# A change to a kernel

A Trainium2 kernel in Tile for eight cores. Each change is traced through the code before it is run; then its result is given, and at the end why.

## The inputs

From the reference program:

~~~python
kernel_name = 'mk_seq_preln_d1_jaxref_r8_f59ed2'
_drawn_inputs = setup_float32
def setup_float32(seed: int=0):
    np.random.seed(seed)
    _w = jnp.asarray
    def _L0_attn_setup():
        import jax, jax.numpy as jnp
        import numpy as np
        NUM_HEADS = 16
        def _stablemax3_s(x):
            pos = 1.0 + x * (1.0 + 0.5 * x * (1.0 + x / 3.0))
            neg = 1.0 / (1.0 - x * (1.0 - 0.5 * x * (1.0 - x / 3.0)))
            return jnp.where(x >= 0, pos, neg)
        def stablemax3(logits, axis=-1):
            logits = logits - jnp.max(logits, axis=axis, keepdims=True)
            s = _stablemax3_s(logits)
            return s / jnp.sum(s, axis=axis, keepdims=True)
        key = jax.random.key(0)
        k1, k2, k3 = jax.random.split(key, 3)
        B, S, D = (2, 256, 128)
        x = jax.random.normal(k1, (B, S, D), dtype=jnp.float32)
        w_qkv = jax.random.normal(k2, (3 * D, D), dtype=jnp.float32) * 0.02
        w_out = jax.random.normal(k3, (D, D), dtype=jnp.float32) * 0.02
        b_out = jnp.zeros((D,), dtype=jnp.float32)
        return {'x': x, 'w_qkv': w_qkv, 'w_out': w_out, 'b_out': b_out}
    _L0_attn_in = _L0_attn_setup()
    def _L0_ffn_setup():
        import jax, jax.numpy as jnp
        import numpy as np
        B, S, D, F, E, K = (4, 256, 128, 512, 4, 2)
        key = jax.random.key(0)
        k = jax.random.split(key, 6)
        x = jax.random.normal(k[0], (B, S, D), jnp.float32)
        router_w = jax.random.normal(k[1], (D, E), jnp.float32) * D ** (-0.5)
        router_b = jnp.zeros((E,), jnp.float32)
        w1 = jax.random.normal(k[2], (E, D, F), jnp.float32) * 0.02
        w3 = jax.random.normal(k[3], (E, D, F), jnp.float32) * 0.02
        w2 = jax.random.normal(k[4], (E, F, D), jnp.float32) * 0.02
        return {'x': x, 'router_w': router_w, 'router_b': router_b, 'w1': w1, 'w3': w3, 'w2': w2}
    _L0_ffn_in = _L0_ffn_setup()
    _d = {'L0_attn_x': _L0_attn_in['x'], 'L0_attn_w_qkv': _L0_attn_in['w_qkv'], 'L0_attn_w_out': _L0_attn_in['w_out'], 'L0_attn_b_out': _L0_attn_in['b_out'], 'L0_ffn_router_w': _L0_ffn_in['router_w'], 'L0_ffn_router_b': _L0_ffn_in['router_b'], 'L0_ffn_w1': _L0_ffn_in['w1'], 'L0_ffn_w3': _L0_ffn_in['w3'], 'L0_ffn_w2': _L0_ffn_in['w2']}
    _x0 = _d['L0_attn_x']
    _d['L0_attn_x'] = jax.random.normal(jax.random.fold_in(jax.random.key(0), 1), (32, 256, 128), dtype=_x0.dtype)
    del _x0
    return _d
def setup_float32(seed=0):
    import zlib
    import numpy as np
    out = dict(_drawn_inputs(seed))
    spreads = {'L0_attn_b_out': (0.0, 0.1), 'L0_ffn_router_b': (0.0, 0.8)}
    factors = {'L0_attn_w_qkv': 8.0,
     'L0_attn_w_out': 8.0,
     'L0_ffn_router_w': 8.0,
     'L0_ffn_w1': 6.373,
     'L0_ffn_w3': 6.343,
     'L0_ffn_w2': 6.352}
    for name, (base, spread) in spreads.items():
        noise = np.random.default_rng([zlib.crc32(name.encode()), seed]).standard_normal(out[name].shape)
        drawn = base * np.exp(spread * noise) if base else spread * noise
        out[name] = jnp.asarray(drawn.astype(out[name].dtype))
    for name, factor in factors.items():
        out[name] = (out[name] * factor).astype(out[name].dtype)
    return out
def setup_inputs():
    return {k: jnp.asarray(v).astype(jnp.bfloat16) for k, v in setup_float32(0).items()}
~~~

## The kernel

This version passes the check below. Lines that stand in the diff are not repeated here, as marked.

~~~python
# ... lines 1 to 3 stand in the diff
from concourse.masks import make_identity
# ... lines 5 to 25 stand in the diff
        pb = st.enter_context(tc.psum_pool(name="pbig", bufs=1))
        pm = st.enter_context(tc.psum_pool(name="pmisc", bufs=1))
        V, S, P, G = nc.vector, nc.scalar, nc.tensor, nc.gpsimd
        every = [cp.tile([128, 8, 256], BF, name=f"every{b}") for b in range(NB)]
        cc = st.enter_context(
# ... lines 31 to 275 stand in the diff
                cc.wait_inc(sems[b], inc, acquire=[every[b][:]])
# ... lines 277 to 288 stand in the diff
~~~

## The check

Each version is built for the chip and then run in the instruction-level simulator with its race detector on. The run must end, and the outputs must be finite and agree with the reference within bounds. A version can fail by a data race, a semaphore race, a deadlock, NaN or inf, wrong values, a read of memory that it has not written, or a refusal by the build. The simulator fills memory that was never written with NaN and refuses most reads of bytes that still belong to an earlier tile. Tile gives a tile its slot at its first write; tiles of one tag take their slots in the order in which the code first writes them, while other ready work may be reordered; a deadlock over slots is found when the kernel is built.

## Change 1, to the kernel above

~~~diff
--- before.py
+++ after.py
@@ -1,3 +1,4 @@
+from contextlib import ExitStack
 import concourse.bass as bass
 import concourse.tile as tile
 from concourse import mybir
@@ -5,21 +6,26 @@
 A = mybir.AluOpType
 F = mybir.ActivationFunctionType
 AX = mybir.AxisListType
+ET = mybir.EngineType
 BF = mybir.dt.bfloat16
+F16 = mybir.dt.float16
 F32 = mybir.dt.float32
+I32 = mybir.dt.int32
 EPS = 1e-5
 SCALE = 8.0 ** -0.5
 ROOT = 0.5960716379833215
 QC = 3.0 + 0.75 * ROOT * ROOT
+SH_HI = 1.595703125
+SH_LO = 1.0 + ROOT - SH_HI
 NB = 4
 GROUP = 2
+NT = GROUP * 256
 def input_shard_spec():
     return {"L0_attn_x": (("core_a", "core_b", "hbm"), None, None)}
 def kernel(tc, ins, outs):
     nc = tc.nc
     x_d = ins["L0_attn_x"]
     out_d = outs[0]
-    from contextlib import ExitStack
     with ExitStack() as st:
         cp = st.enter_context(tc.sbuf_pool(name="const", bufs=1))
         wp = st.enter_context(tc.sbuf_pool(name="work", bufs=2))
@@ -31,245 +37,320 @@
             tc.collective(replica_groups=[list(range(8))], shared_outs=[e[:] for e in every], sems=NB)
         )
         sems = cc.sems
+        xs = [cp.tile([128, 2, 128], BF, name=f"x{b}") for b in range(NB)]
+        wqkv = cp.tile([128, 3, 128], BF, name="wqkv")
+        wo = cp.tile([128, 128], BF, name="wo")
+        bo = cp.tile([1, 128], BF, name="bo")
+        rw = cp.tile([128, 4], BF, name="rw")
+        rb = cp.tile([1, 4], BF, name="rb")
+        w1 = cp.tile([128, 4, 512], BF, name="w1")
+        w3 = cp.tile([128, 4, 512], BF, name="w3")
+        w2 = cp.tile([128, 16, 128], BF, name="w2")
+        def loadx(b):
+            nc.sync.dma_start(out=xs[b][:], in_=x_d[b].rearrange("(p c) d -> p c d", c=2))
+        loadx(0)
+        nc.sync.dma_start(out=wqkv[:], in_=ins["L0_attn_w_qkv"].rearrange("(k r) d -> r k d", k=3))
+        for b in range(1, NB):
+            loadx(b)
+        nc.sync.dma_start(out=wo[:], in_=ins["L0_attn_w_out"][:, :])
+        nc.sync.dma_start(out=bo[:], in_=ins["L0_attn_b_out"][None, :])
+        nc.sync.dma_start(out=rw[:], in_=ins["L0_ffn_router_w"][:, :])
+        nc.sync.dma_start(out=rb[:], in_=ins["L0_ffn_router_b"][None, :])
+        nc.sync.dma_start(out=w1[:], in_=ins["L0_ffn_w1"].rearrange("e d f -> d e f"))
+        nc.sync.dma_start(out=w3[:], in_=ins["L0_ffn_w3"].rearrange("e d f -> d e f"))
+        nc.sync.dma_start(out=w2[:], in_=ins["L0_ffn_w2"].rearrange("e (c f) d -> f (e c) d", f=128))
+        st.enter_context(tc.manual_schedule(engines={ET.DVE, ET.Activation}))
         S.preload_act_table_set("natural_log_exp_and_others")
-        xs = []
-        for b in range(NB):
-            t = cp.tile([128, 2, 128], BF, name=f"x{b}")
-            nc.sync.dma_start(out=t[:], in_=x_d[b].rearrange("(p c) d -> p c d", c=2))
-            xs.append(t)
-        wqkv = cp.tile([128, 3, 128], BF, name="wqkv")
-        S.dma_start(out=wqkv[:], in_=ins["L0_attn_w_qkv"].rearrange("(k r) d -> r k d", k=3))
-        wo = cp.tile([128, 128], BF, name="wo")
-        S.dma_start(out=wo[:], in_=ins["L0_attn_w_out"][:, :])
-        bo = cp.tile([1, 128], BF, name="bo")
-        S.dma_start(out=bo[:], in_=ins["L0_attn_b_out"][None, :])
-        rw = cp.tile([128, 4], BF, name="rw")
-        S.dma_start(out=rw[:], in_=ins["L0_ffn_router_w"][:, :])
-        rb = cp.tile([1, 4], BF, name="rb")
-        S.dma_start(out=rb[:], in_=ins["L0_ffn_router_b"][None, :])
-        w1 = cp.tile([128, 4, 512], BF, name="w1")
-        nc.sync.dma_start(out=w1[:], in_=ins["L0_ffn_w1"].rearrange("e d f -> d e f"))
-        w3 = cp.tile([128, 4, 512], BF, name="w3")
-        nc.sync.dma_start(out=w3[:], in_=ins["L0_ffn_w3"].rearrange("e d f -> d e f"))
-        w2 = cp.tile([128, 16, 128], BF, name="w2")
-        nc.sync.dma_start(out=w2[:], in_=ins["L0_ffn_w2"].rearrange("e (c f) d -> f (e c) d", f=128))
         ident = cp.tile([128, 128], BF, name="ident")
         make_identity(nc, ident[:])
+        ident16 = cp.tile([128, 128], F16, name="ident16")
+        V.tensor_copy(ident16[:], ident[:])
         ones = cp.tile([1, 128], BF, name="ones")
         V.memset(ones[:], 1.0)
-        masks = cp.tile([128, 4], F32, name="masks")
-        V.tensor_reduce(out=masks[:], in_=ident[:].rearrange("p (g j e) -> p j g e", g=4, j=4), axis=AX.XY, op=A.add)
-        sel4 = cp.tile([128, 4], F32, name="sel4")
-        V.tensor_reduce(
-            out=sel4[:], in_=ident[:].rearrange("p (g u r j) -> p j g u r", g=4, u=4, r=2, j=4)[:, :, :, 0, :], axis=AX.XY, op=A.add
-        )
-        sel = cp.tile([128, 4, 128], BF, name="sel")
-        V.tensor_copy(sel[:], sel4[:].unsqueeze(2).to_broadcast([128, 4, 128]))
-        mms = [cp.tile([128, 2, 4, 32], BF, name=f"mm{i}") for i in range(2)]
-        for m in mms:
-            G.memset(m[:], 0.0)
-        vaugs = [cp.tile([128, 2, 16, 9], BF, name=f"vaug{i}") for i in range(2)]
-        for v in vaugs:
-            G.memset(v[:], 1.0)
-        tie = cp.tile([128, 4, 4], F32, name="tie")
-        V.memset(tie[:], 0.0)
-        for e in range(1, 4):
-            V.memset(tie[:, e, 0:e], 1.0)
         epst = cp.tile([128, 1], F32, name="epst")
         V.memset(epst[:], EPS)
         sqb = cp.tile([128, 1], F32, name="sqb")
         V.memset(sqb[:], -1.5 * ROOT)
-        qcb = cp.tile([128, 1], F32, name="qcb")
+        masks = cp.tile([128, 4], F32, name="masks")
+        sel6 = cp.tile([128, 4], F32, name="sel6")
+        selc = cp.tile([128, 4], F32, name="selc")
+        sel = cp.tile([128, 4, 128], F16, name="sel")
+        mms = [cp.tile([128, 2, 4, 32], F16, name=f"mm{i}") for i in range(2)]
+        for m in mms:
+            G.memset(m[:], 0.0)
+            G.memset(m[:, :, :, 4:6], 1.0)
+        vaugs = [cp.tile([128, 2, 16, 9], F16, name=f"vaug{i}") for i in range(NB)]
+        for v in vaugs:
+            G.memset(v[:], 1.0)
+        tie = cp.tile([128, GROUP * 2, 4, 4], F32, name="tie")
+        G.memset(tie[:], 0.0)
+        for e in range(1, 4):
+            G.memset(tie[:, :, e, 0:e], 1.0)
         wT = cp.tile([128, 4, 128], BF, name="wT")
-        wps = pm.tile([128, 4, 128], BF, name="wps", tag="misc", bufs=1)
-        for k in range(3):
-            P.transpose(wps[:, k, :], wqkv[:, k, :], ident[:])
-        P.transpose(wps[:, 3, :], wo[:], ident[:])
-        V.tensor_copy(wT[:], wps[:])
-        def layernorm(src_ps, dst, tagn):
-            mv = wp.tile([128, 2, 2], F32, name="mv", tag=tagn + "mv")
+        def misc(shape, dt, name):
+            return pm.tile(shape, dt, name=name, tag="misc", bufs=1)
+        def consts():
+            V.tensor_reduce(out=masks[:], in_=ident[:].rearrange("p (g j e) -> p j g e", g=4, j=4), axis=AX.XY, op=A.add)
+            V.tensor_scalar(out=masks[:], in0=masks[:], scalar1=-SCALE, scalar2=None, op0=A.mult)
+            iv = ident[:].rearrange("p (g r) -> p r g", g=4)
+            V.tensor_reduce(out=sel6[:], in_=iv[:, 0:4, :], axis=AX.X, op=A.add)
+            V.tensor_reduce(out=selc[:, 0:2], in_=iv[:, 4:6, :], axis=AX.X, op=A.add)
+            V.tensor_scalar(out=selc[:, 2:3], in0=selc[:, 0:1], scalar1=SH_HI, scalar2=None, op0=A.mult)
+            V.scalar_tensor_tensor(out=selc[:, 3:4], in0=selc[:, 1:2], scalar=SH_LO, in1=selc[:, 2:3], op0=A.mult, op1=A.add)
+            V.tensor_scalar(out=sel6[:], in0=sel6[:], scalar1=selc[:, 3:4], scalar2=None, op0=A.add)
+            V.tensor_copy(sel[:], sel6[:].unsqueeze(2).to_broadcast([128, 4, 128]))
+        def weights_T():
+            wps = misc([128, 4, 128], BF, "wps")
+            for k in range(3):
+                P.transpose(wps[:, k, :], wqkv[:, k, :], ident[:])
+            S.copy(wT[:, 0:3], wps[:, 0:3])
+        def wo_T():
+            wps = misc([128, 128], BF, "wps2")
+            P.transpose(wps[:], wo[:], ident[:])
+            S.copy(wT[:, 3], wps[:])
+        mvs1 = cp.tile([128, NB, 2, 2], F32, name="mvs1")
+        rs1 = cp.tile([128, NB, 2], F32, name="rs1")
+        def stats(src, mv):
+            st6 = wp.tile([128, 2, 6], F32, name="st6", bufs=3)
             for c in range(2):
-                st6 = wp.tile([128, 6], F32, name="st6", tag=tagn + "st6")
-                V.bn_stats(out=st6[:], in_=src_ps[:, c, :])
-                V.bn_aggr(out=mv[:, c, :], in_=st6[:])
-            rs = wp.tile([128, 2], F32, name="rs", tag=tagn + "rs")
-            S.activation(rs[:], mv[:, :, 1], F.Ln, bias=epst[:])
-            S.activation(rs[:], rs[:], F.Exp, scale=-0.5)
+                V.bn_stats(out=st6[:, c], in_=src[:, c, :])
             for c in range(2):
-                V.tensor_scalar(
-                    out=dst[:, c, :], in0=src_ps[:, c, :], scalar1=mv[:, c, 0:1], scalar2=rs[:, c : c + 1], op0=A.subtract, op1=A.mult
+                V.bn_aggr(out=mv[:, c, :], in_=st6[:, c])
+        def rstd_act(dst, var):
+            S.activation(dst, var, F.Ln, bias=epst[:])
+            S.activation(dst, dst, F.Exp, scale=-0.5)
+        def rstd_newton(dst, var, n):
+            ve = wp.tile([128, n], F32, name="ve", tag="nve")
+            h = wp.tile([128, n], F32, name="nh", tag="nh")
+            y2 = wp.tile([128, n], F32, name="ny2", tag="ny2")
+            V.tensor_scalar(out=ve[:], in0=var, scalar1=EPS, scalar2=None, op0=A.add)
+            V.tensor_scalar(out=h[:].bitcast(I32), in0=ve[:].bitcast(I32), scalar1=1, scalar2=None, op0=A.logical_shift_right)
+            V.tensor_scalar(out=dst.bitcast(I32), in0=h[:].bitcast(I32), scalar1=-1.0, scalar2=float(0x5F3759DF), op0=A.mult, op1=A.add)
+            for _ in range(3):
+                V.tensor_tensor(out=y2[:], in0=dst, in1=dst, op=A.mult)
+                V.scalar_tensor_tensor(out=y2[:], in0=y2[:], scalar=-0.5, in1=ve[:], op0=A.mult, op1=A.mult)
+                V.scalar_tensor_tensor(out=dst, in0=y2[:], scalar=1.5, in1=dst, op0=A.add, op1=A.mult)
+        def normalize(eng, src, dst, mv, rs):
+            for c in range(2):
+                eng.tensor_scalar(
+                    out=dst[:, c, :], in0=src[:, c, :], scalar1=mv[:, c, 0:1], scalar2=rs[:, c : c + 1], op0=A.subtract, op1=A.mult
                 )
-        def transpose2(src, dst, eng):
-            tp = pm.tile([128, 2, 128], BF, name="tp", tag="misc", bufs=1)
-            for c in range(2):
-                P.transpose(tp[:, c, :], src[:, c, :], ident[:])
-            if eng is S:
-                S.copy(dst[:], tp[:])
-            else:
-                V.tensor_copy(dst[:], tp[:])
-        qTs, kms = {}, {}
-        def pre(b):
-            xn = wp.tile([128, 2, 128], BF, name="xn")
-            layernorm(xs[b], xn, "l1")
-            xnT = wp.tile([128, 2, 128], BF, name="xnT")
-            transpose2(xn, xnT, V)
-            qk = pm.tile([128, 2, 256], F32, name="qk", tag="misc", bufs=1)
-            for k in range(2):
-                P.matmul(qk[:, k, :], lhsT=wT[:, k, :], rhs=xnT[:].rearrange("p c t -> p (c t)"), start=True, stop=True)
-            qT = wp.tile([128, 256], BF, name="qT")
-            S.copy(qT[:], qk[:, 0, :])
-            kT = wp.tile([128, 256], BF, name="kT")
-            S.mul(kT[:], qk[:, 1, :], -SCALE)
-            km = wp.tile([128, 4, 256], BF, name="km")
+        def transp(src_list, out_ps):
+            for i, s in enumerate(src_list):
+                P.transpose(out_ps[:, i, :], s, ident16[:])
+        qks, kms = {}, {}
+        def pre_stages(b, first):
+            d = {}
+            def s_norm():
+                d["xn"] = wp.tile([128, 2, 128], F16, name="xn")
+                normalize(V if first else G, xs[b], d["xn"], mvs1[:, b], rs1[:, b])
+            def s_T():
+                tp = misc([128, 2, 128], F16, "tp")
+                transp([d["xn"][:, c, :] for c in range(2)], tp)
+                d["xnT"] = wp.tile([128, 2, 128], F16, name="xnT")
+                (S.copy if first else V.tensor_copy)(d["xnT"][:], tp[:])
+            def s_qk():
+                qk = misc([128, 2, 256], F32, "qk")
+                for k in range(2):
+                    P.matmul(qk[:, k, :], lhsT=wT[:, k, :], rhs=d["xnT"][:].rearrange("p c t -> p (c t)"), start=True, stop=True)
+                qks[b] = cp.tile([128, 2, 256], F16, name=f"qk{b}")
+                S.copy(qks[b][:], qk[:])
+            def s_km():
+                kms[b] = cp.tile([128, 4, 256], F16, name=f"km{b}")
+                for j in range(4):
+                    (V if first and j % 2 == 0 else G).tensor_scalar(
+                        out=kms[b][:, j, :], in0=qks[b][:, 1, :], scalar1=masks[:, j : j + 1], scalar2=0.0, op0=A.mult, op1=A.add
+                    )
+            def s_v():
+                vps = misc([128, 2, 128], F32, "vps")
+                for c in range(2):
+                    P.matmul(vps[:, c, :], lhsT=d["xnT"][:, c, :], rhs=wT[:, 2, :], start=True, stop=True)
+                S.copy(vaugs[b][:, :, :, 0:8], vps[:].rearrange("p c (h e) -> p c h e", e=8))
+            return [s_norm, s_T, s_qk, s_km, s_v]
+        def a_half(n, sc):
+            b, g = divmod(n, 4)
+            r = slice(32 * g, 32 * g + 32)
+            a = pb.tile([128, 4, 256], F32, name="a", tag="a", bufs=1)
             for j in range(4):
-                G.tensor_scalar(out=km[:, j, :], in0=kT[:], scalar1=masks[:, j : j + 1], scalar2=0.0, op0=A.mult, op1=A.add)
-            vps = pm.tile([128, 2, 128], F32, name="vps", tag="misc", bufs=1)
-            for c in range(2):
-                P.matmul(vps[:, c, :], lhsT=xnT[:, c, :], rhs=wT[:, 2, :], start=True, stop=True)
-            va = vaugs[b % 2]
-            V.tensor_copy(va[:, :, :, 0:8], vps[:].rearrange("p c (h e) -> p c h e", e=8))
-            qTs[b], kms[b] = qT, km
-        mxs = {}
-        def amax(b):
-            qT, km = qTs[b], kms[b]
-            mx = wp.tile([128, 2, 4, 4], F32, name="mx")
-            for sc in range(2):
-                for g in range(4):
-                    r = slice(32 * g, 32 * g + 32)
-                    a = pb.tile([128, 4, 256], F32, name="a", tag="a", bufs=1)
-                    for j in range(4):
-                        P.matmul(a[:, j, :], lhsT=qT[r, sc * 128 : sc * 128 + 128], rhs=km[r, j, :], start=True, stop=True, tile_position=(32 * g, 0))
-                    V.tensor_reduce(out=mx[:, sc, g, :], in_=a[:], axis=AX.X, op=A.min, negate=True)
-            mm = mms[b % 2]
-            V.tensor_scalar(out=mm[:, :, :, 0:4], in0=mx[:], scalar1=1.0 + ROOT, scalar2=None, op0=A.add)
-            for sc in range(2):
-                V.scalar_tensor_tensor(
-                    out=mm[:, sc, :, 4:8], in0=mx[:, sc], scalar=1.0 + ROOT, in1=mm[:, sc, :, 0:4], op0=A.add, op1=A.subtract
-                )
-            mT = wp.tile([128, 256], BF, name="mT")
-            tp = pm.tile([128, 2, 128], BF, name="tp", tag="misc", bufs=1)
-            for c in range(2):
-                P.transpose(tp[:, c, :], mm[:, c].rearrange("p g r -> p (g r)"), ident[:])
-            V.tensor_copy(mT[:], tp[:].rearrange("p c t -> p (c t)"))
-            mxs[b] = mT
-        x2Ts, xgTs, oTs = {}, {}, {}
-        def attn(b):
-            qT, km, mT, va = qTs[b], kms[b], mxs[b], vaugs[b % 2]
-            pv = pm.tile([128, 2, 16, 9], F32, name="pv", tag="pv", bufs=1)
-            for g in range(4):
-                r = slice(32 * g, 32 * g + 32)
-                r8 = slice(32 * g, 32 * g + 8)
-                u = wp.tile([128, 2, 4, 256], BF, name="u")
-                for t in range(2):
-                    z = pb.tile([128, 4, 256], F32, name="z", tag="z", bufs=2)
-                    for j in range(4):
-                        P.matmul(z[:, j, :], lhsT=sel[r8, j, :], rhs=mT[r8, :], start=(j % 2 == 0), stop=False, tile_position=(32 * g, 0))
-                        P.matmul(z[:, j, :], lhsT=km[r, j, t * 128 : t * 128 + 128], rhs=qT[r, :], start=False, stop=(j % 2 == 1), tile_position=(32 * g, 0))
-                    w = wp.tile([128, 4, 256], BF, name="w", bufs=3)
-                    S.activation(w[:], z[:], F.Square, bias=sqb[:])
-                    V.scalar_tensor_tensor(
-                        out=u[:, t].rearrange("p j s -> p (j s)"), in0=w[:].rearrange("p j s -> p (j s)"), scalar=QC,
-                        in1=z[:].rearrange("p j s -> p (j s)"), op0=A.add, op1=A.mult,
-                    )
-                L = wp.tile([128, 2, 4, 256], F32, name="L")
-                S.activation(L[:], u[:], F.Ln)
-                p = wp.tile([128, 2, 4, 256], BF, name="p")
-                S.activation(p[:], L[:], F.Exp, scale=-1.0)
-                for j in range(4):
-                    h = 4 * g + j
-                    for sc in range(2):
-                        for t in range(2):
-                            first = g == 0 and j == 0 and sc == 0 and t == 0
-                            last = g == 3 and j == 3 and sc == 1 and t == 1
-                            P.matmul(pv[:, sc, h, :], lhsT=p[:, t, j, sc * 128 : sc * 128 + 128], rhs=va[:, t, h, :], start=first, stop=last)
-            rc = wp.tile([128, 2, 16], F32, name="rc")
-            V.reciprocal(rc[:], pv[:, :, :, 8])
-            o = wp.tile([128, 2, 128], BF, name="o")
-            V.tensor_tensor(
-                out=o[:].rearrange("p c (h e) -> p c h e", e=8), in0=pv[:, :, :, 0:8],
-                in1=rc[:].unsqueeze(3).to_broadcast([128, 2, 16, 8]), op=A.mult,
+                P.matmul(a[:, j, :], lhsT=qks[b][r, 0, sc * 128 : sc * 128 + 128], rhs=kms[b][r, j, :], start=True, stop=True, tile_position=(32 * g, 0))
+            V.tensor_reduce(out=mms[b % 2][:, sc, g, 0:4], in_=a[:], axis=AX.X, op=A.min, negate=True)
+        mTs = {}
+        def m_T(ns):
+            b = ns[0] // 4
+            gs = [n % 4 for n in ns]
+            tp = misc([128, 2, 128], F16, "mtp")
+            transp([mms[b % 2][:, c].rearrange("p g r -> p (g r)") for c in range(2)], tp)
+            mT = wp.tile([128, 2, 128], F16, name="mT", bufs=4)
+            lo, hi = 32 * gs[0], 32 * gs[-1] + 32
+            S.copy(mT[lo:hi], tp[lo:hi])
+            for n in ns:
+                mTs[n] = mT
+        ws, us, Ls, ps, zs, pvs = {}, {}, {}, {}, {}, {}
+        def z_sq(n, t):
+            b, g = divmod(n, 4)
+            r = slice(32 * g, 32 * g + 32)
+            r6 = slice(32 * g, 32 * g + 6)
+            z = pb.tile([128, 4, 256], F32, name="z", tag="z", bufs=2)
+            for j in range(4):
+                P.matmul(z[:, j, :], lhsT=sel[r6, j, :], rhs=mTs[n][r6].rearrange("p c s -> p (c s)"), start=(j % 2 == 0), stop=False, tile_position=(32 * g, 0))
+                P.matmul(z[:, j, :], lhsT=kms[b][r, j, t * 128 : t * 128 + 128], rhs=qks[b][r, 0, :], start=False, stop=(j % 2 == 1), tile_position=(32 * g, 0))
+            w = wp.tile([128, 4, 256], BF, name="w", bufs=3)
+            S.activation(w[:], z[:], F.Square, bias=sqb[:])
+            zs[t], ws[t] = z, w
+        def z_stt(n, t):
+            if t == 0:
+                us[n] = wp.tile([128, 2, 1024], F32, name="u")
+            V.scalar_tensor_tensor(
+                out=us[n][:, t], in0=ws[t][:].rearrange("p j s -> p (j s)"), scalar=QC,
+                in1=zs[t][:].rearrange("p j s -> p (j s)"), op0=A.add, op1=A.mult,
             )
-            oT = wp.tile([128, 2, 128], BF, name="oT", bufs=GROUP + 1)
-            transpose2(o, oT, S)
-            oTs[b] = oT
-            x2 = pm.tile([128, 2, 128], F32, name="x2", tag="misc", bufs=1)
-            resid(x2, b, True)
-            xn2 = wp.tile([128, 2, 128], BF, name="xn2")
-            layernorm(x2, xn2, "l2")
-            gb = b % GROUP
-            if gb == 0:
-                x2Ts[b // GROUP] = wp.tile([128, GROUP, 256], BF, name="x2T", bufs=2)
-                xgTs[b // GROUP] = wp.tile([128, 4, GROUP, 256], BF, name="xgT", bufs=2)
-            x2T, xgT = x2Ts[b // GROUP], xgTs[b // GROUP]
-            transpose2(xn2, x2T[:, gb].rearrange("p (c t) -> p c t", c=2), S)
-            lg = pm.tile([128, 2, 4], F32, name="lg", tag="misc", bufs=1)
-            for c in range(2):
-                P.matmul(lg[:, c, :], lhsT=x2T[:, gb, c * 128 : c * 128 + 128], rhs=rw[:], start=(c == 0), stop=False)
-                P.matmul(lg[:, c, :], lhsT=ones[:], rhs=rb[:], start=False, stop=(c == 1))
-            l = wp.tile([128, 2, 4], F32, name="l")
-            V.tensor_copy(l[:], lg[:])
-            m1 = wp.tile([128, 2], F32, name="m1")
-            V.tensor_reduce(out=m1[:], in_=l[:], axis=AX.X, op=A.max)
-            le = wp.tile([128, 2, 4], F32, name="le")
-            V.tensor_tensor(out=le[:], in0=l[:], in1=m1[:].unsqueeze(2).to_broadcast([128, 2, 4]), op=A.subtract)
-            S.activation(le[:], le[:], F.Exp)
-            dd = wp.tile([128, 2, 4, 4], F32, name="dd")
-            rk = wp.tile([128, 2, 4, 4], F32, name="rk")
-            for c in range(2):
-                V.tensor_tensor(
-                    out=dd[:, c], in0=l[:, c].unsqueeze(1).to_broadcast([128, 4, 4]),
-                    in1=l[:, c].unsqueeze(2).to_broadcast([128, 4, 4]), op=A.subtract,
-                )
-                V.scalar_tensor_tensor(out=rk[:, c], in0=dd[:, c], scalar=0.0, in1=tie[:], op0=A.is_equal, op1=A.mult)
-                V.scalar_tensor_tensor(out=rk[:, c], in0=dd[:, c], scalar=0.0, in1=rk[:, c], op0=A.is_gt, op1=A.add)
-            rank = wp.tile([128, 2, 4], F32, name="rank")
-            V.tensor_reduce(out=rank[:], in_=rk[:], axis=AX.X, op=A.add)
-            ge = wp.tile([128, 2, 4], F32, name="ge")
-            V.scalar_tensor_tensor(out=ge[:], in0=rank[:], scalar=1.5, in1=le[:], op0=A.is_lt, op1=A.mult)
-            gs = wp.tile([128, 2], F32, name="gs")
-            V.tensor_reduce(out=gs[:], in_=ge[:], axis=AX.X, op=A.add)
-            V.reciprocal(gs[:], gs[:])
-            gate = wp.tile([128, 2, 4], F32, name="gate")
-            V.tensor_tensor(out=gate[:], in0=ge[:], in1=gs[:].unsqueeze(2).to_broadcast([128, 2, 4]), op=A.mult)
-            xg = wp.tile([128, 2, 4, 128], BF, name="xg")
-            for c in range(2):
-                for e in range(4):
-                    G.tensor_scalar(out=xg[:, c, e, :], in0=xn2[:, c, :], scalar1=gate[:, c, e : e + 1], scalar2=0.0, op0=A.mult, op1=A.add)
-            gt = pm.tile([128, 4, 2, 128], BF, name="gt", tag="misc", bufs=1)
-            for e in range(4):
-                for c in range(2):
-                    P.transpose(gt[:, e, c, :], xg[:, c, e, :], ident[:])
-            V.tensor_copy(xgT[:, :, gb], gt[:].rearrange("p e c t -> p e (c t)"))
+        def ln(n):
+            L = wp.tile([128, 2, 1024], F32, name="L")
+            S.activation(L[:], us[n][:], F.Ln)
+            Ls[n] = L
+        def ex(n):
+            p = wp.tile([128, 2, 4, 256], F16, name="p")
+            S.activation(p[:].rearrange("p t j s -> p t (j s)"), Ls[n][:], F.Exp, scale=-1.0)
+            b, g = divmod(n, 4)
+            if g == 0:
+                pvs[b] = pm.tile([128, 2, 16, 9], F32, name="pv", tag="pv", bufs=1)
+            pv = pvs[b]
+            for j in range(4):
+                h = 4 * g + j
+                for sc in range(2):
+                    for t in range(2):
+                        first = g == 0 and j == 0 and sc == 0 and t == 0
+                        last = g == 3 and j == 3 and sc == 1 and t == 1
+                        P.matmul(pv[:, sc, h, :], lhsT=p[:, t, j, sc * 128 : sc * 128 + 128], rhs=vaugs[b][:, t, h, :], start=first, stop=last)
+        oTs, xn2s, x2Ts, xgTs, gates = {}, {}, {}, {}, {}
         def resid(ps, b, last):
             for c in range(2):
                 P.matmul(ps[:, c, :], lhsT=ident[:], rhs=xs[b][:, c, :], start=(c == 0), stop=False)
                 P.matmul(ps[:, c, :], lhsT=oTs[b][:, c, :], rhs=wT[:, 3, :], start=False, stop=False)
                 P.matmul(ps[:, c, :], lhsT=ones[:], rhs=bo[:], start=False, stop=(last and c == 1))
-        def ffn(q):
-            x2T, xgT = x2Ts[q], xgTs[q]
-            NT = GROUP * 256
-            hg = wp.tile([128, 16, NT], BF, name="hg", bufs=1)
-            for e in range(4):
-                for f2 in range(2):
-                    h1 = pb.tile([128, 2, NT], F32, name="h1", tag="a", bufs=1)
-                    h3 = pb.tile([128, 2, NT], F32, name="h3", tag="z", bufs=2)
-                    for i in range(2):
-                        fs = slice((f2 * 2 + i) * 128, (f2 * 2 + i) * 128 + 128)
-                        P.matmul(h1[:, i, :], lhsT=w1[:, e, fs], rhs=x2T[:].rearrange("p b t -> p (b t)"), start=True, stop=True)
-                    for i in range(2):
-                        fs = slice((f2 * 2 + i) * 128, (f2 * 2 + i) * 128 + 128)
-                        P.matmul(h3[:, i, :], lhsT=w3[:, e, fs], rhs=xgT[:, e].rearrange("p b t -> p (b t)"), start=True, stop=True)
-                    s1 = wp.tile([128, 2, NT], BF, name="s1", bufs=2)
-                    S.activation(s1[:], h1[:], F.Silu)
-                    k0 = e * 4 + f2 * 2
-                    V.tensor_tensor(out=hg[:, k0 : k0 + 2, :], in0=s1[:], in1=h3[:], op=A.mult)
+        def post_stages(b):
+            d = {}
+            q, gb = divmod(b, GROUP)
+            def s1():
+                d["rc"] = wp.tile([128, 2, 16], F32, name="rc")
+                V.reciprocal(d["rc"][:], pvs[b][:, :, :, 8])
+            def s2():
+                d["o"] = wp.tile([128, 2, 128], F16, name="o")
+                V.tensor_tensor(
+                    out=d["o"][:].rearrange("p c (h e) -> p c h e", e=8), in0=pvs[b][:, :, :, 0:8],
+                    in1=d["rc"][:].unsqueeze(3).to_broadcast([128, 2, 16, 8]), op=A.mult,
+                )
+            def s3():
+                tp = misc([128, 2, 128], F16, "tp")
+                transp([d["o"][:, c, :] for c in range(2)], tp)
+                oTs[b] = cp.tile([128, 2, 128], F16, name=f"oT{b}")
+                S.copy(oTs[b][:], tp[:])
+            def s4():
+                d["x2"] = pm.tile([128, 2, 128], F32, name="x2", tag="pv", bufs=1)
+                resid(d["x2"], b, True)
+                d["mv"] = wp.tile([128, 2, 2], F32, name="mv2")
+                stats(d["x2"], d["mv"])
+            def s5():
+                d["rs"] = wp.tile([128, 2], F32, name="rs2")
+                rstd_newton(d["rs"][:], d["mv"][:, :, 1], 2)
+            def s6():
+                xn2s[b] = cp.tile([128, 2, 128], F16, name=f"xn2{b}")
+                normalize(V, d["x2"], xn2s[b], d["mv"], d["rs"])
+            def s7():
+                if gb == 0:
+                    x2Ts[q] = cp.tile([128, GROUP, 256], F16, name=f"x2T{q}")
+                    xgTs[q] = cp.tile([128, 4, GROUP, 256], F16, name=f"xgT{q}")
+                tp = misc([128, 2, 128], F16, "tp")
+                transp([xn2s[b][:, c, :] for c in range(2)], tp)
+                S.copy(x2Ts[q][:, gb].rearrange("p (c t) -> p c t", c=2), tp[:])
+            return [s1, s2, s3, s4, s5, s6, s7]
+        def gate_stages(q):
+            T = GROUP * 2
+            d = {}
+            def g1():
+                lg = misc([128, T, 4], F32, "lg")
+                x2T = x2Ts[q][:].rearrange("p b t -> p (b t)")
+                for c in range(T):
+                    P.matmul(lg[:, c, :], lhsT=x2T[:, c * 128 : c * 128 + 128], rhs=rw[:], start=(c == 0), stop=False)
+                    P.matmul(lg[:, c, :], lhsT=ones[:], rhs=rb[:], start=False, stop=(c == T - 1))
+                d["l"] = wp.tile([128, T, 4], F32, name="l")
+                V.tensor_copy(d["l"][:], lg[:])
+            def g2():
+                l = d["l"]
+                dd = wp.tile([128, T, 4, 4], F32, name="dd")
+                for c in range(T):
+                    G.tensor_tensor(
+                        out=dd[:, c], in0=l[:, c].unsqueeze(1).to_broadcast([128, 4, 4]),
+                        in1=l[:, c].unsqueeze(2).to_broadcast([128, 4, 4]), op=A.subtract,
+                    )
+                d["dd"] = dd
+            def g3():
+                fl = "p a b c -> p (a b c)"
+                dd = d["dd"][:].rearrange(fl)
+                rk = wp.tile([128, T, 4, 4], F32, name="rk")
+                V.scalar_tensor_tensor(out=rk[:].rearrange(fl), in0=dd, scalar=0.0, in1=tie[:].rearrange(fl), op0=A.is_equal, op1=A.mult)
+                V.scalar_tensor_tensor(out=rk[:].rearrange(fl), in0=dd, scalar=0.0, in1=rk[:].rearrange(fl), op0=A.is_gt, op1=A.add)
+                rank = wp.tile([128, T, 4], F32, name="rank")
+                V.tensor_reduce(out=rank[:], in_=rk[:], axis=AX.X, op=A.add)
+                d["rank"] = rank
+            def g4():
+                ls = wp.tile([128, T, 4], F32, name="ls")
+                V.scalar_tensor_tensor(out=ls[:], in0=d["rank"][:], scalar=1.5, in1=d["l"][:], op0=A.is_lt, op1=A.mult)
+                sm = wp.tile([128, T], F32, name="sm")
+                V.tensor_reduce(out=sm[:], in_=ls[:], axis=AX.X, op=A.add)
+                th = wp.tile([128, T, 4], F32, name="th")
+                V.scalar_tensor_tensor(out=th[:], in0=sm[:].unsqueeze(2).to_broadcast([128, T, 4]), scalar=-0.5, in1=d["l"][:], op0=A.mult, op1=A.add)
+                S.activation(th[:], th[:], F.Tanh)
+                d["th"] = th
+            def g5():
+                hs = wp.tile([128, T, 4], F32, name="hs")
+                V.tensor_scalar(out=hs[:], in0=d["rank"][:], scalar1=1.5, scalar2=0.5, op0=A.is_lt, op1=A.mult)
+                gt = wp.tile([128, T, 4], F32, name="gate")
+                V.scalar_tensor_tensor(out=gt[:], in0=d["th"][:], scalar=1.0, in1=hs[:], op0=A.add, op1=A.mult)
+                gates[q] = gt
+            def xg(gb):
+                b = q * GROUP + gb
+                def f():
+                    x = wp.tile([128, 2, 4, 128], F16, name="xg")
+                    for e in range(4):
+                        for c in range(2):
+                            (G if c == 0 else V).tensor_scalar(
+                                out=x[:, c, e, :], in0=xn2s[b][:, c, :], scalar1=gates[q][:, gb * 2 + c, e : e + 1], scalar2=0.0, op0=A.mult, op1=A.add
+                            )
+                    d[gb] = x
+                def t():
+                    ps = misc([128, 4, 2, 128], F16, "xgp")
+                    for e in range(4):
+                        for c in range(2):
+                            P.transpose(ps[:, e, c, :], d[gb][:, c, e, :], ident16[:])
+                    S.copy(xgTs[q][:, :, gb], ps[:].rearrange("p e c t -> p e (c t)"))
+                return [f, t]
+            return [g1, g2, g3, g4, g5] + xg(0) + xg(1)
+        hgs = {}
+        def ffn_chunk(q, i):
+            e, f2 = divmod(i, 2)
+            if i == 0:
+                hgs[q] = cp.tile([128, 16, NT], BF, name=f"hg{q}")
+            h1 = pb.tile([128, 2, NT], F32, name="h1", tag="a", bufs=1)
+            h3 = pb.tile([128, 2, NT], F32, name="h3", tag="z", bufs=2)
+            for k in range(2):
+                fs = slice((f2 * 2 + k) * 128, (f2 * 2 + k) * 128 + 128)
+                P.matmul(h1[:, k, :], lhsT=w1[:, e, fs], rhs=x2Ts[q][:].rearrange("p b t -> p (b t)"), start=True, stop=True)
+            for k in range(2):
+                fs = slice((f2 * 2 + k) * 128, (f2 * 2 + k) * 128 + 128)
+                P.matmul(h3[:, k, :], lhsT=w3[:, e, fs], rhs=xgTs[q][:, e].rearrange("p b t -> p (b t)"), start=True, stop=True)
+            s1 = wp.tile([128, 2, NT], BF, name="s1", bufs=2)
+            S.activation(s1[:], h1[:], F.Silu)
+            k0 = e * 4 + f2 * 2
+            V.tensor_tensor(out=hgs[q][:, k0 : k0 + 2, :], in0=s1[:], in1=h3[:], op=A.mult)
+        def finish(q):
             for gb in range(GROUP):
                 b = q * GROUP + gb
-                y = pm.tile([128, 2, 128], F32, name="y", tag="misc", bufs=1)
+                y = pm.tile([128, 2, 128], F32, name="y", tag="pv", bufs=1) if gb else misc([128, 2, 128], F32, "y")
                 resid(y, b, False)
                 for c in range(2):
                     for k in range(16):
-                        P.matmul(y[:, c, :], lhsT=hg[:, k, gb * 256 + c * 128 : gb * 256 + c * 128 + 128], rhs=w2[:, k, :], start=False, stop=(c == 1 and k == 15))
+                        P.matmul(y[:, c, :], lhsT=hgs[q][:, k, gb * 256 + c * 128 : gb * 256 + c * 128 + 128], rhs=w2[:, k, :], start=False, stop=(c == 1 and k == 15))
                 ob = wp.tile([128, 256], BF, name="ob")
                 S.copy(ob[:], y[:].rearrange("p c d -> p (c d)"))
                 inc = cc.remote_dma_broadcast_einops(every[b][:], ob[:], remote_sem=sems[b], repeat="R p f -> S p R f")
@@ -277,12 +358,85 @@
                 nc.sync.dma_start(
                     out=out_d.rearrange("(r b) (p c) d -> b p r (c d)", b=NB, c=2)[b], in_=every[b][:]
                 )
-        pre(0)
-        amax(0)
-        for b in range(NB):
-            if b + 1 < NB:
-                pre(b + 1)
-                amax(b + 1)
-            attn(b)
-            if b % GROUP == GROUP - 1:
-                ffn(b // GROUP)
+        from collections import deque
+        queue = deque()
+        def slot(n=1):
+            for _ in range(n):
+                if queue:
+                    queue.popleft()()
+        stats(xs[0], mvs1[:, 0])
+        rstd_act(rs1[:, 0], mvs1[:, 0, :, 1])
+        weights_T()
+        p0 = pre_stages(0, True)
+        p0[0]()
+        p0[1]()
+        consts()
+        for f in p0[2:4]:
+            f()
+        a_half(0, 0)
+        a_half(0, 1)
+        m_T([0])
+        a_half(1, 0)
+        a_half(1, 1)
+        m_T([1])
+        queue.append(p0[4])
+        def ln1_rest():
+            for b in range(1, NB):
+                stats(xs[b], mvs1[:, b])
+            rstd_act(rs1[:, 1:NB], mvs1[:, 1:NB, :, 1])
+        queue.append(ln1_rest)
+        queue.extend(pre_stages(1, False))
+        queue.append(wo_T)
+        halves = [(n, sc) for n in range(2, 16) for sc in range(2)]
+        hi = 0
+        per_step = {0: 3, 1: 3}
+        pairs_done = {}
+        for k in range(16):
+            b, g = divmod(k, 4)
+            reds = halves[hi : hi + per_step.get(k, 2)]
+            hi += len(reds)
+            def red():
+                if reds:
+                    n, sc = reds.pop(0)
+                    a_half(n, sc)
+                    if sc == 1 and n % 2 == 1:
+                        queue.appendleft(lambda n=n: m_T([n - 1, n]))
+            z_sq(k, 0)
+            red()
+            ns = 2 if k == 0 else 1
+            slot(ns)
+            if k > 0:
+                ln(k - 1)
+            z_stt(k, 0)
+            slot(ns)
+            z_sq(k, 1)
+            red()
+            while reds:
+                red()
+            slot(ns)
+            if k > 0:
+                ex(k - 1)
+                if g == 0:
+                    queue.extend(post_stages(b - 1))
+                    if (b - 1) % GROUP == GROUP - 1:
+                        queue.extend(gate_stages((b - 1) // GROUP))
+                if g == 1 and b + 2 < NB:
+                    queue.extend(pre_stages(b + 2, False))
+            z_stt(k, 1)
+            slot(ns)
+        while queue:
+            slot()
+        ln(15)
+        ex(15)
+        tail = deque(post_stages(3) + gate_stages(1))
+        for i in range(8):
+            ffn_chunk(0, i)
+            for _ in range(2 if i > 0 else 1):
+                if tail:
+                    tail.popleft()()
+        while tail:
+            tail.popleft()()
+        finish(0)
+        for i in range(8):
+            ffn_chunk(1, i)
+        finish(1)
~~~

### Trace

1. The diff in order.
 - Header: adds `ET`, `F16`, `I32`, `SH_HI`/`SH_LO`, `NT`.
 - Loads: all move to `nc.sync`, and a manual schedule is entered for DVE and Activation.
 - Constants: `ident16`, `sel6`/`selc`/`sel`, `mms` with ones in columns 4:6, four `vaugs`, a wider `tie`.
 - Stage functions: `misc` tag (1 bank), `stats`, `rstd_newton`, `pre_stages`, `a_half` (tag `a`), `m_T`, `z_sq`/`z_stt` (tag `z`), `ln`, `ex` (tag `pv`), `post_stages` (its `x2` moves from `misc` to tag `pv`), `gate_stages`, `ffn_chunk`, `finish` (second `y` on `pv`).
 - Driver: a `deque` of stages popped by `slot()` among 16 steps, then a tail.

2. PSUM banks. `a` is 4 KiB, 2 banks once; `z` is 2 banks twice; `misc` tops out at 2 KiB (`qk`, `xgp`), 1 bank; `pv` is 1152 bytes, 1 bank. The total is 2+4+1+1 = 8 banks, all of PSUM. It fits, with one slot each for `misc` and `pv`.

3. First reads of the new constants. `masks`, `sel6`, `selc` and `sel` are written in `consts()`, called before `p0[2:4]`, so before `s_km` and `z_sq`. `vaugs[b]` is set to ones by `G.memset`, then columns 0:8 by `s_v`; each `b` now has its own. `mms` is zeroed whole and 4:6 set to ones, so `m_T([0])` transposes no unwritten bytes. `mT[lo:hi]` is partial, but `z_sq` reads only `r6` of group g, inside lo:hi. No unwritten read appears.

4. `sel` rows. Rows 0..3 of a group select `mm` column j; columns 4 and 5 of `mm` hold 1.0. `sel6[:]` holds the one-hot over rows 0..3, and `selc[:, 3:4]`, nonzero on rows 4 and 5, adds SH_HI and SH_LO. The sum is 1+ROOT, as in the old code. Values agree.

5. New operands. GpSimd stages (`normalize` with `G`, `s_km`, `g2`, `xg`) read `xs`, `qks`, `l`, `xn2s`, all SBUF. `s6` reads PSUM `x2` on Vector. The float16 transposes use 2-byte output from 2-byte input with `ident16`, as the Trainium skill's PSUM page permits for a transpose. In `rstd_newton` the integer arithmetic runs through fp32 and loses low bits; that seed is only a guess which three iterations refine.

6. Does the single `pv` slot change hands in a satisfiable order? Takers: `pv(b)` in `ex(4b)`, called at step k=4b+1 before that step's fourth slot; and `x2(b)` in `s4`. `pv(b)` is last read by `s2` of `post_stages(b)`, `x2(b)` by `s6`. The queue must be run by hand.

7. Queue, first trips. At the start it holds p0[4], ln1_rest, five stages of pre(1), wo_T: 8 entries. k=0 has `ns = 2` and four slot calls, so all 8 pop. k=1: `(3,1)` puts m_T([2,3]) in front and it pops; `ex(0)` takes `pv(0)`; pre(2) is queued and its first stage pops. k=2 pops two, then m_T([4,5]), then one. k=3 pops the last. Every `mTs[n]` so far exists before `z_sq(n)`.

8. k=4 and 5. k=4: m_T([6,7]) pops; `ex(3)`; post(0) is queued; s1 pops. k=5: s2, s3, s4 pop before `ex(4)`. So the order on the tag is `pv(0)`, `x2(0)`, `pv(1)`. `pv(1)` waits for s6, which pops at k=6. Could that block DVE? DVE meanwhile needs `z_stt(5,1)`, s5 and a reduction of `a`, fed by TensorE work on other tags; TensorE is not in the manual schedule, so it need not stand behind `pv(1)`. This change of hands closes.

9. k=6 to 9. k=6: s6, s7, m_T([8,9]), then pre(3) stage one; k=7 pops its other four. k=8: m_T([10,11]), `ex(7)`, then post(1) (7 entries) and gate(0) (5+2+2 = 9 entries) are queued; s1 pops. k=9: s2, s3, s4, then `ex(8)` takes `pv(2)`, then s5. The order `x2(1)`, `pv(2)` is sound as before.

10. k=10 to 12, with the gate backlog. k=10: s6, s7; `(13,1)` puts m_T([12,13]) in front, which pops; then g1. k=11: reductions are for n=14, even, so no m_T; g2, g3, g4, g5 pop. k=12: the first `xg(0)` pair pops; `(15,1)` puts m_T([14,15]) in front, which pops. After `ex(11)`, post(2) is appended behind the `xg(1)` pair, and the last slot pops f of `xg(1)`. Left: t, s1 to s7.

11. k=13. The three slots before `ex` pop t, s1, s2. Then `ex(12)` has g == 0 and executes `pvs[b] = pm.tile([128, 2, 16, 9], F32, name="pv", tag="pv", bufs=1)`, whose first write follows in its matmul: `pv(3)` takes the slot that s2 frees. The fourth slot pops s3. k=14: the first slot pops s4, so `x2(2)` comes after `pv(3)` on this one-slot tag. The order of step 8 is reversed here, because two leftover `xg(1)` entries stood ahead of post(2).

12. Can `x2(2)` get its slot? It needs `pv(3)` released. `pv(3)` is also written by `ex(13)`, `ex(14)`, `ex(15)` and read by s1 and s2 of `post_stages(3)`, which exist only in `tail`. DVE keeps written order: `stats(d["x2"], d["mv"])` of s4 stands at k=14 ahead of `z_stt(14, 0)`, hence ahead of `us[14]`, `ln(14)`, `ex(14)`, and of `V.reciprocal(d["rc"][:], pvs[b][:, :, :, 8])` for b=3. So `x2(2)` waits for readers of `pv(3)` that stand behind its own reader on DVE. Reordering TensorE cannot help: the same tag keeps first-write order and the DVE order is fixed. The cycle has no exit.

13. Remaining places. `y` with gb=1 takes `pv` after the tail, which is sound by itself. The `inc`/`wait_inc` pair keeps one semaphore per b. The large tiles (`hg` 16 KiB twice, `u` and `L` 8 KiB twice each) stay within the partition limit.

14. Weighing. Operands, first writers and banks hold; the one certain fault is the `pv` slot cycle at k=13/14, independent of timing and due to surface while the schedule is built, before any value is computed. The forecast is a deadlock.

Verdict before the run: it deadlocks (chance of passing: 4 in 100).

### Result

The version deadlocked.

~~~text
concourse.bass_interp.DeadlockException: Deadlock detected!
Tile h1_1489 (needed by I-1491, InstMatmult from kernel.py::338) is waiting for a slot of tag 'a' of pool 'pbig' (bufs=1); all of that tag's slots are held by h1_1478.
Tile x2_1340 (needed by I-1341, InstMatmult from kernel.py::228) is waiting for a slot of tag 'pv' of pool 'pmisc' (bufs=1); all of that tag's slots are held by pv_1306.
Tile z_1412 (needed by I-1413, InstMatmult from kernel.py::195) is waiting for a slot of tag 'z' (without tag= or offset=, a tile's tag is its name) of pool 'pbig' (bufs=2); all of that tag's slots are held by z_1329, z_1373.
If the tiles on a line above must be live at the same time, raise bufs= for their tag or give some of them another tag.
Core 0, ins I-1342, InstMatmult from kernel.py::229 deadlocked waiting for instruction I-1341, InstMatmult from kernel.py::228 to start in instruction I-1342
Core 0, ins I-1343, InstMatmult from kernel.py::230 deadlocked waiting for instruction I-1342, InstMatmult from kernel.py::229 to start in instruction I-1343
Core 0, ins I-1344, InstMatmult from kernel.py::228 deadlocked waiting for instruction I-1343, InstMatmult from kernel.py::230 to start in instruction I-1344
Core 0, ins I-1345, InstMatmult from kernel.py::229 deadlocked waiting for instruction I-1343, InstMatmult from kernel.py::230 to start in instruction I-1345
Core 0, ins I-1345, InstMatmult from kernel.py::229 deadlocked waiting for instruction I-1344, InstMatmult from kernel.py::228 to start in instruction I-1345
Core 0, ins I-1346, InstMatmult from kernel.py::230 deadlocked waiting for instruction I-1343, InstMatmult from kernel.py::230 to start in instruction I-1346
Core 0, ins I-1346, InstMatmult from kernel.py::230 deadlocked waiting for instruction I-1345, InstMatmult from kernel.py::229 to start in instruction I-1346
[cut]
~~~

## Trying a fix

Steps 11 and 12 found it: `pv_1306` is `pv(3)`, `x2_1340` is `x2(2)`; the waits on tags `a` and `z` are likely consequences. The line `queue.extend(post_stages(b - 1))` queues post(2) behind two `xg(1)` entries; post stages must go first, so `s4` precedes `ex(12)`.

~~~diff
--- before.py
+++ after.py
@@ -418,5 +418,5 @@
                 ex(k - 1)
                 if g == 0:
-                    queue.extend(post_stages(b - 1))
+                    queue.extendleft(reversed(post_stages(b - 1)))
                     if (b - 1) % GROUP == GROUP - 1:
                         queue.extend(gate_stages((b - 1) // GROUP))
~~~

At k=12 the fourth slot pops s1; k=13 pops s2, s3, s4 before `ex(12)`, with no m_T in between, as at k=5 and k=9. At k=4 and k=8 the queue is empty, so nothing changes there. The displaced `xg(1)` pair pops at k=14, before `ffn_chunk(0, 0)`. No memory is added. The remaining risk is a race or a value error that the deadlock hid, chiefly from the float16 maxima; a pass is likely. Chance of passing: 85 in 100.

The patched version passed the check.

The run confirms that putting the post stages first removes the slot cycle, and it showed no race or value error; the patched version was not run on a chip. The patch cures the fault by changing stage order only and adds no wait of its own. It gives up the early place of the `xg(1)` pair, now popped at k=14. More `slot` calls before `ex(12)` would be another place to mend.

## Why change 1 failed

Tiles that share a one-slot tag take it in the order in which the code first writes them. Each holder's last reader must therefore be able to run before the next holder's first reader on an engine kept in code order by `manual_schedule`. In the kernel before the change `x2` had the tag `misc`, and `attn(b)` was written out whole, so no other batch's `x2` could be first written between `pv` of a batch and its readers. After the change `x2(2)`, now on tag `pv`, is first written between `pv(3)` and its readers, and its own reader on DVE stands ahead of them.

On a chip. The build stops while the instructions are being ordered, so no program exists and nothing reaches a chip.

The trace in hindsight. The forecast was right. Step 12 decided it, resting on the queue run of steps 7 to 11. The recount gives the same pops, from the 8 starting entries to t and s1 to s7 left after k=12. The patched version changes only where post(2) enters the queue, since the queue is empty when post(0) and post(1) enter it, and it passes.

To carry over. When stages popped from a shared queue take a one-slot tag that the main loop also takes, run the queue to the last batch: a backlog can put a stage's tile behind the next long-lived tile, whose readers stand later on an engine kept in code order.
